# A change to a kernel

A Trainium2 kernel in raw Bass. Each change is traced through the code before it is run; then its result is given, and at the end why.

## The inputs

The reference program's inputs, by name, type and shape:

~~~text
L0_attn_x: float32 [8, 512, 128]
L0_attn_wq: float32 [128, 128]
L0_attn_wk: float32 [128, 128]
L0_attn_wv: float32 [128, 128]
L0_attn_wo: float32 [128, 128]
L0_attn_norm1_w: float32 [128]
L0_attn_norm2_w: float32 [128]
L0_attn_w1: float32 [512, 128]
L0_attn_w2: float32 [128, 512]
L0_attn_w3: float32 [512, 128]
L0_ffn_w1_w: float32 [512, 128]
L0_ffn_w1_s: float32 [512]
L0_ffn_w2_w: float32 [512, 128]
L0_ffn_w2_s: float32 [512]
L0_ffn_h1_w: float32 [512, 512]
L0_ffn_h1_s: float32 [512]
L0_ffn_h2_w: float32 [512, 512]
L0_ffn_h2_s: float32 [512]
L0_ffn_w3_w: float32 [128, 512]
L0_ffn_w3_s: float32 [128]
~~~

## The kernel

This version passes the check below. Parts that the changes do not touch are left out, as marked.

~~~python
from contextlib import ExitStack
import concourse.bass as bass
from concourse import mybir
F32 = mybir.dt.float32
F32R = mybir.dt.float32r
BF16 = mybir.dt.bfloat16
I32 = mybir.dt.int32
ALU = mybir.AluOpType
ACT = mybir.ActivationFunctionType
AX_X = mybir.AxisListType.X
P = 128
B, S, D = 8, 512, 128
NT = S // P
HID = 512
KC = HID // P
# ... lines 16 to 21 left out
HI, LO = 0, 1
EXACT_W = [(HI, HI), (HI, LO)]
ALL4 = [(HI, HI), (LO, HI), (LO, LO), (HI, LO)]
SPLIT3 = [(HI, HI), (LO, HI), (HI, LO)]
# ... lines 26 to 28 left out
class BankPlan:
    def __init__(self, uses, banks):
        self.uses, self.banks, self.n = uses, banks, len(uses)
        self.index = {name: i for i, (name, _) in enumerate(uses)}
        assert len(self.index) == self.n
        self.per = {e: sum(r == e for _, r in uses) for e in ("act", "dve")}
    def bank(self, name):
        return self.banks[self.index[name] % len(self.banks)]
    def filled(self, it, name):
        return it * self.n + (self.index[name] + 1)
    def read(self, it, name):
        i = self.index[name]
        who = self.uses[i][1]
        return it * self.per[who] + (self.per[who] + sum(r == who for _, r in self.uses[:i + 1]))
    def last_user(self, it, name):
        i = self.index[name] % len(self.banks)
        before = [k for k in range(self.index[name]) if k % len(self.banks) == i]
        if before:
            k = before[-1]
            return self.uses[k][1], self.read(it, self.uses[k][0])
        k = [k for k in range(self.n) if k % len(self.banks) == i][-1]
# ... lines 50 to 56 stand in the diff
    for layer in ("h1", "h2"):
        uses += [((layer, j, c), "act") for j in range(2) for c in range(KC)]
    uses += [(("y", j), "act") for j in range(2)]
# ... lines 60 to 72 stand in the diff
        last = pe.matmul(out, weights(k, w), data(k, d), start=(n == 0), stop=(n == len(order) - 1))
    return last
class Ffn:
    NSLOT = 4
    def __init__(self, nc, sb, sem, psum, constants, weights, plan, inner):
        self.nc, self.psum, self.plan = nc, psum, plan
        self.w, self.fw = constants, weights
        self.xn = sb("xn", [P, 2, NT, D], F32)
        self.xT = sb("xT", [P, 2, 2, S], F32R)
        self.g = sb("g", [P, self.NSLOT, S], F32)
        self.hf = sb("hf", [P, self.NSLOT, S], F32)
        self.H = sb("H", [P, 2, 2, KC, 2, S], F32R)
        self.yT = sb("yT", [P, 2, S], F32)
        self.stats = sb("stats", [P, 2, NT, 6], F32)
        self.mv = sb("mv", [P, 2, NT, 2], F32)
        self.var = sb("var", [P, 2, NT], F32)
        self.rstd = sb("rstd", [P, 2, NT], F32)
        self.spare = sb("spare", [P, 4], F32)
        self.filled = sem("banks_filled")
# ... lines 92 to 97 stand in the diff
        self.per = self.first + 6 * KC
        self.norms = 2 if inner else 1
    def read_sem(self, who):
        return self.act_read if who == "act" else self.dve_read
    def slot(self, layer, j, c):
        base = {"ia": 0, "a": self.first, "h1": self.first + 2 * KC, "h2": self.first + 4 * KC}[layer]
        return base + KC * j + c
    def bank(self, name):
        return self.psum[:, self.plan.bank(name), :]
    def norm_count(self, it, which, j):
        return (it * self.norms + which) * 2 + (j + 1)
    def pool_rstd(self, pool, it, which, j, mean_square):
        n = self.norm_count(it, which, j)
        pool.wait_ge(self.moments, n)
        steps = (n - 1) * 3
        if mean_square:
            self.nc.gpsimd.tensor_tensor(self.rstd[:, j], self.mv[:, j, :, 0], self.mv[:, j, :, 0],
                                         ALU.mult).then_inc(self.pool_step, 1)
            pool.wait_ge(self.pool_step, steps + 1)
            self.nc.gpsimd.tensor_tensor(self.var[:, j], self.mv[:, j, :, 1], self.rstd[:, j],
                                         ALU.add).then_inc(self.pool_step, 1)
            pool.wait_ge(self.pool_step, steps + 2)
            self.nc.gpsimd.tensor_tensor(self.var[:, j], self.var[:, j], self.w.eps[:, :],
                                         ALU.add).then_inc(self.pool_step, 1)
        else:
            self.nc.gpsimd.tensor_tensor(self.var[:, j], self.mv[:, j, :, 1], self.w.eps[:, :],
                                         ALU.add).then_inc(self.pool_step, 3)
        pool.wait_ge(self.pool_step, steps + 3)
        self.nc.gpsimd.tensor_tensor(self.rstd[:, j], self.var[:, j], self.w.minus_half[:, 0:NT],
                                     ALU.pow).then_inc(self.rstd_ready, 1)
    def dve_moments(self, dve, j, src):
        for i in range(NT):
            last = self.nc.vector.bn_stats(self.stats[:, j, i], src[:, i, :])
        last.then_inc(self.stats_ready, 1)
    def dve_aggregate(self, dve, j):
        for i in range(NT):
            last = self.nc.vector.bn_aggr(self.mv[:, j, i], self.stats[:, j, i])
        last.then_inc(self.moments, 1)
    def dve_normalise(self, dve, it, which, j, src, subtract_mean):
        n = self.norm_count(it, which, j)
        dve.wait_ge(self.rstd_ready, n)
        for i in range(NT):
            if subtract_mean:
                last = self.nc.vector.tensor_scalar(self.xn[:, j, i], src[:, i, :], self.mv[:, j, i, 0:1],
                                                    self.rstd[:, j, i:i + 1], ALU.subtract, ALU.mult)
            else:
# ... lines 144 to 178 stand in the diff
    def pe_hidden(self, pe, it, j, layer, before, w, src, parts):
        for c in range(KC):
            bank = self.pe_bank(pe, it, (layer, j, c))
            order = [(k, wp, dp) for k in range(KC) for wp, dp in parts]
            for n, (k, wp, dp) in enumerate(order):
                if c == 0 and n % len(parts) == 0:
                    pe.wait_ge(self.lo_ready, it * self.per + self.slot(before, j, k) + 1)
                last = pe.matmul(bank, w[:, wp, k, c * P:(c + 1) * P], self.H[:, j, src, k, dp],
                                 start=(n == 0), stop=(n == len(order) - 1))
            last.then_inc(self.filled, 1)
    def pe_out(self, pe, it, j, name, before, w, src, parts):
        bank = self.pe_bank(pe, it, (name, j))
        order = [(k, wp, dp) for k in range(KC) for wp, dp in parts]
        for n, (k, wp, dp) in enumerate(order):
            if n % len(parts) == 0:
                pe.wait_ge(self.lo_ready, it * self.per + self.slot(before, j, k) + 1)
            last = pe.matmul(bank, w[:, wp, k, :], self.H[:, j, src, k, dp],
                             start=(n == 0), stop=(n == len(order) - 1))
        last.then_inc(self.filled, 1)
    def pe_transpose_out(self, pe, it, j, name, yname):
        bank = self.pe_bank(pe, it, (name, j))
        pe.wait_ge(self.act_read, self.plan.read(it, (yname, j)))
        for i in range(NT):
# ... lines 202 to 210 stand in the diff
                act.wait_ge(self.filled, self.plan.filled(it, (aname, j, c)))
                kw = {} if scale is None else {"scale": scale[:, c:c + 1]}
                act.activation(self.g[:, idx % self.NSLOT], self.bank((aname, j, c)), ACT.Silu,
                               **kw).then_inc(self.act_read, 1)
            if c > 0:
                idx = self.slot(aname, j, c - 1)
                uname = "iu" if aname == "ia" else "u"
                act.wait_ge(self.dve_read, self.plan.read(it, (uname, j, c - 1)))
                act.activation(self.H[:, j, dst, c - 1, HI], self.hf[:, idx % self.NSLOT],
                               ACT.Copy).then_inc(self.hi_ready, 1)
    def act_hidden(self, act, it, j, layer, scale, dst):
        for c in range(KC):
            idx = self.slot(layer, j, c)
            act.wait_ge(self.filled, self.plan.filled(it, (layer, j, c)))
            act.activation(self.H[:, j, dst, c, HI], self.bank((layer, j, c)), ACT.Gelu,
                           scale=scale[:, c:c + 1]).then_inc(self.hi_ready, 1)
            self.act_slot_free(act, it, idx)
            act.activation(self.g[:, idx % self.NSLOT], self.bank((layer, j, c)), ACT.Gelu,
                           scale=scale[:, c:c + 1]).then_inc(self.act_read, 1)
    def act_out(self, act, it, j, name, scale):
# ... lines 231 to 238 stand in the diff
                    dve.wait_ge(self.lo_ready, it * self.per + idx - self.NSLOT + 1)
                dve.wait_ge(self.act_read, self.plan.read(it, (aname, j, c)))
                dve.wait_ge(self.filled, self.plan.filled(it, (uname, j, c)))
                slot = idx % self.NSLOT
                s = 1.0 if scale is None else scale[:, c:c + 1]
                self.nc.vector.scalar_tensor_tensor(self.hf[:, slot], self.bank((uname, j, c)), s, self.g[:, slot],
                                                    ALU.mult, ALU.mult).then_inc(self.dve_read, 1)
            if c > 0:
                idx = self.slot(aname, j, c - 1)
                dve.wait_ge(self.hi_ready, it * self.per + idx + 1)
                self.nc.vector.tensor_tensor(self.H[:, j, dst, c - 1, LO], self.hf[:, idx % self.NSLOT],
                                             self.H[:, j, dst, c - 1, HI].bitcast(F32),
                                             ALU.subtract).then_inc(self.lo_ready, 1)
    def dve_hidden(self, dve, it, j, layer, dst):
        for c in range(KC):
            idx = self.slot(layer, j, c)
            dve.wait_ge(self.act_read, self.plan.read(it, (layer, j, c)))
            self.nc.vector.tensor_tensor(self.H[:, j, dst, c, LO], self.g[:, idx % self.NSLOT],
                                         self.H[:, j, dst, c, HI].bitcast(F32),
                                         ALU.subtract).then_inc(self.lo_ready, 1)
# ... lines 259 to 278 stand in the diff
            self.act_first(act, it, j, "a", w.scale[:, 0], 0)
        for j in range(2):
            self.act_hidden(act, it, j, "h1", w.scale[:, 2], 1)
        for j in range(2):
            self.act_hidden(act, it, j, "h2", w.scale[:, 3], 0)
        for j in range(2):
            self.act_out(act, it, j, "y", w.half_s3[:, 0:1])
# ... lines 286 to 296 left out
def attention_uses(last):
    def maxima(g, units):
        return [(("max", g, u), "dve") for u in units]
    def following(uses):
        return [] if last else uses
    uses = following([(("hT",), "dve")] + [(("qkv", i), "dve") for i in range(NT)]
# ... lines 303 to 324 left out
        self.wa = sb("wa", [P, 2, 4 * D], F32R)
# ... lines 326 to 340 left out
        self.spare = sb("spare", [P, 1], F32)
# ... lines 342 to 354 left out
class Attention:
    def __init__(self, nc, bufs, psum, w, x, y2, plan, sem, shared, first):
        self.nc, self.t, self.psum, self.w, self.x, self.y2, self.plan = nc, bufs, psum, w, x, y2, plan
        self.first = first
        self.ext_loaded, self.m_loaded = shared
        self.s_filled = sem("filled")
        self.s_act_read = sem("act_read")
        self.s_dve_read = sem("dve_read")
        self.s_stats_ready = sem("stats_ready")
        self.s_moments = sem("moments")
# ... lines 365 to 382 left out
    def bank(self, name):
        return self.psum[:, self.plan.bank(name), :]
    def pe_bank(self, pe, b, name):
        who, value = self.plan.last_user(b, name)
        pe.wait_ge(self.s_act_read if who == "act" else self.s_dve_read, value)
        return self.bank(name)
    def dve_moments(self, dve, b, s):
        for i in range(NT):
            last = self.nc.vector.bn_stats(self.t.stats[:, i], self.x[:, s, i, :])
        last.then_inc(self.s_stats_ready, 1)
    def dve_aggregate(self, dve, b):
        for i in range(NT):
            last = self.nc.vector.bn_aggr(self.t.mv[:, i], self.t.stats[:, i])
        last.then_inc(self.s_moments, 1)
    def pool_factors(self, pool, b):
# ... lines 398 to 400 left out
        g.tensor_tensor(t.small[:, 0], var, self.w.eps[:, :], ALU.add).then_inc(self.s_pool_step, 1)
# ... lines 402 to 404 left out
        g.tensor_tensor(t.small[:, 1], var, t.rstd[:, :], ALU.mult).then_inc(self.s_pool_step, 1)
# ... lines 406 to 413 left out
    def dve_normalise(self, dve, b, s):
        t = self.t
        dve.wait_ge(self.s_factors, b + 1)
        for i in range(NT):
            last = self.nc.vector.tensor_scalar(t.hn[:, i], self.x[:, s, i, :], t.mv[:, i, 0:1], t.both[:, i:i + 1],
                                                ALU.subtract, ALU.mult)
        last.then_inc(self.s_hn_ready, 1)
# ... lines 421 to 426 left out
        bank = self.pe_bank(pe, b, ("hT",))
# ... lines 428 to 431 left out
    def act_hT(self, act, b):
        act.wait_ge(self.s_filled, self.plan.filled(b, ("hT",)))
        act.activation(self.t.hT[:, HI], self.bank(("hT",)), ACT.Copy,
                       scale=self.w.norms[:, 0:1]).then_inc(self.s_hT_hi, 1)
    def dve_hT(self, dve, b):
        t, bank, weight = self.t, self.bank(("hT",)), self.w.norms[:, 0:1]
# ... lines 438 to 444 left out
        bank = self.pe_bank(pe, b, ("qkv", i))
# ... lines 446 to 541 left out
        bank = self.pe_bank(pe, b, ("mT", g)).bitcast(BF16)
# ... lines 543 to 557 left out
    def pieces(self, u):
# ... lines 559 to 610 left out
    def act_context(self, act, b, g):
        act.wait_ge(self.s_ctx, b * NG + (g + 5))
        act.activation(self.t.ctxs[:, g % 2], self.psum[:, CTX_BANK, :], ACT.Copy).then_inc(self.s_ctx_read, 1)
    def pe_ctxT(self, pe, b, g):
        bank = self.pe_bank(pe, b, ("ctxT", g))
# ... lines 616 to 619 left out
    def dve_ctxT(self, dve, b, g):
        t, v = self.t, self.nc.vector
        ctx = self.bank(("ctxT", g)).rearrange("p (i h c) -> p i h c", i=NT, h=HG)
        dve.wait_ge(self.s_filled, self.plan.filled(b, ("ctxT", g)))
        v.reciprocal(t.recip[:, g % 2], ctx[:, :, :, DK]).then_inc(self.s_recips, 1)
        dve.wait_ge(self.s_recips, b * NG + (g + 1))
        v.tensor_tensor(t.ctxn[:, :, HG * g:HG * (g + 1), :], ctx[:, :, :, 0:DK],
                        t.recip[:, g % 2].unsqueeze(3).to_broadcast([P, NT, HG, DK]),
                        ALU.mult).then_inc(self.s_dve_read, 1)
    def pe_cT(self, pe, b):
        bank = self.pe_bank(pe, b, ("cT",))
        pe.wait_ge(self.s_dve_read, self.plan.read(b, ("ctxT", NG - 1)))
# ... lines 632 to 635 left out
    def act_cT(self, act, b):
        act.wait_ge(self.s_filled, self.plan.filled(b, ("cT",)))
        act.activation(self.t.cT[:, HI], self.bank(("cT",)), ACT.Copy).then_inc(self.s_cT_hi, 1)
    def dve_cT(self, dve, b):
        t, bank = self.t, self.bank(("cT",))
# ... lines 641 to 643 left out
    def pe_wo(self, pe, b):
        t = self.t
        bank = self.pe_bank(pe, b, ("wo",))
        pe.wait_ge(self.s_dve_read, self.plan.read(b, ("cT",)))
        product(pe, bank, lambda k, p: t.wa[:, p, 3 * D:4 * D], lambda k, p: t.cT[:, p], 1,
                SPLIT3).then_inc(self.s_filled, 1)
    def act_wo(self, act, b):
        act.wait_ge(self.s_filled, self.plan.filled(b, ("wo",)))
        act.activation(self.t.aT[:, :], self.bank(("wo",)), ACT.Copy).then_inc(self.s_act_read, 1)
    def pe_attn(self, pe, b):
        bank = self.pe_bank(pe, b, ("attn",))
        pe.wait_ge(self.s_act_read, self.plan.read(b, ("wo",)))
# ... lines 656 to 658 left out
    def dve_attn(self, dve, b, s):
        dve.wait_ge(self.s_filled, self.plan.filled(b, ("attn",)))
        y2, xs = (v[:, s].rearrange("p i d -> p (i d)") for v in (self.y2, self.x))
        self.nc.vector.tensor_tensor(y2, y2, self.bank(("attn",)), ALU.add).then_inc(self.s_dve_read, 1)
        dve.wait_ge(self.s_dve_read, self.plan.read(b, ("attn",)))
        self.nc.vector.tensor_tensor(xs, xs, y2, ALU.add).then_inc(self.s_x_done, 1)
class FfnWeights:
    def __init__(self, nc, sb, sem, drams):
        self.nc = nc
        self.w1, self.w2 = sb("w1", [P, 2, HID], F32R), sb("w2", [P, 2, HID], F32R)
        self.h1, self.h2 = sb("h1", [P, 2, KC, HID], F32R), sb("h2", [P, 2, KC, HID], F32R)
# ... lines 670 to 674 left out
        self.pieces = [(w12[0], raw12[:, 0], self.w1), (w12[1], raw12[:, 1], self.w2),
                       (h[0].rearrange("(k p) o -> p k o", p=P), rawh[0][:, :, :], self.h1),
                       (h[1].rearrange("(k p) o -> p k o", p=P), rawh[1][:, :, :], self.h2),
                       (w3.rearrange("(k p) o -> p k o", p=P), raw3[:, :, :], self.w3)]
        self.loaded = [sem(f"w_loaded{n}") for n in range(len(self.pieces))]
        self.hi_done, self.lo_done = sem("w_hi_done"), sem("w_lo_done")
    def sp_load(self, sp, which):
        for n in which:
            src, raw, _ = self.pieces[n]
            sp.dma_start(raw, src).then_inc(self.loaded[n], 16)
# ... lines 685 to 689 left out
    def dve_lo(self, dve, which):
        for n in which:
            _, raw, split = self.pieces[n]
            dve.wait_ge(self.hi_done, n + 1)
            self.nc.vector.tensor_tensor(split[:, LO], raw, split[:, HI].bitcast(F32),
                                         ALU.subtract).then_inc(self.lo_done, 1)
def bass_macaron(nc, x_in, ffn_w12, ffn_h, ffn_w3, ffn_scales, ffn_s3, attn_qkvo, attn_w13, attn_w2,
                 attn_norms, tables, out):
    half = B // 2
    with ExitStack() as ctx:
        def sem(name):
            return ctx.enter_context(nc.semaphore(name))
        def keep(name, shape, dt):
            return ctx.enter_context(nc.sbuf_tensor(name, shape, dt))
        class Constants:
            scale = keep("scale", [P, 4, KC], F32)
            half_s3 = keep("half_s3", [P, 1], F32)
            norms = keep("norms", [P, 2], F32)
# ... lines 708 to 713 left out
        flag = keep("flag", [1, 1], I32)
        x = keep("x", [P, B, NT, D], F32)
        y2 = keep("y2", [P, B, NT, D], F32)
        psum = ctx.enter_context(nc.psum_tensor("psum", [P, 8, S], F32))
        drams = (ffn_w12, ffn_h, ffn_w3)
        with ExitStack() as scope:
            def sb(name, shape, dt):
# ... lines 721 to 727 stand in the diff
            const_loaded, const_set, w_sum = sem("const_loaded"), sem("const_set"), sem("w_sum")
            sums_added, flag_sum, flag_ready = sem("sums_added"), sem("flag_sum"), sem("flag_ready")
            pieces = list(range(5))
            def x_view(lo, hi):
                return x_in[lo:hi].rearrange("b (i p) d -> p b i d", p=P)
            with nc.Block() as block:
                @block.sync
                def _(sp):
# ... lines 736 to 739 left out
                    sp.dma_start(w.scale[:, :, :], ffn_scales).then_inc(const_loaded, 16)
                    sp.dma_start(w.half_s3[:, :], ffn_s3).then_inc(const_loaded, 16)
                    sp.dma_start(w.norms[:, :], attn_norms).then_inc(const_loaded, 16)
# ... lines 743 to 750 left out
                def _(act):
                    act.sem_inc(f.act_read, plan.per["act"])
                    fw.act_hi(act, pieces)
                    act.wait_ge(const_set, 1)
                    for n, (_, raw, split) in enumerate(fw.pieces):
                        act.wait_ge(fw.lo_done, n + 1)
                        act.activation(raw, split[:, LO].bitcast(F32), ACT.Abs,
                                       accum_out=lo_sums[:, n:n + 1]).then_inc(w_sum, 1)
                    act.wait_ge(const_set, 2)
                    with act.Fori(0, half) as it:
                        f.act_outer(act, it)
# ... lines 762 to 767 stand in the diff
                    nc.vector.memset(ones[:, :], 1.0).then_inc(const_set, 1)
                    dve.wait_ge(x_loaded[0], 16)
                    for j in range(2):
                        f.dve_moments(dve, j, x[:, j])
                    for j in range(2):
                        dve.wait_ge(f.stats_ready, j + 1)
                        f.dve_aggregate(dve, j)
                    fw.dve_lo(dve, pieces)
                    for j in range(2):
                        f.dve_normalise(dve, 0, 0, j, x[:, j], True)
                    dve.wait_ge(const_loaded, 64)
                    nc.vector.tensor_scalar(w.half_s3[:, :], w.half_s3[:, :], 0.5, None,
                                            ALU.mult).then_inc(const_set, 1)
                    dve.wait_ge(w_sum, len(pieces))
                    nc.vector.tensor_reduce(lo_sums[:, 7:8], lo_sums[:, 0:5], AX_X,
                                            ALU.add).then_inc(sums_added, 1)
# ... lines 784 to 812 stand in the diff
                    pair(half - 1, None)
                @block.tensor
                def _(pe):
                    pe.wait_ge(const_loaded, 64)
                    pe.wait_ge(sums_added, 1)
                    pe.matmul(psum[0:1, 0, 0:1], lo_sums[:, 7:8], ones[:, :], start=True,
# ... lines 819 to 830 stand in the diff
            bufs = AttentionBuffers(sb)
            raw = sb("raw", [P, 4 * D], F32)
            raw_mask = sb("raw_mask", [P, P], F32)
            shared = sem("ext_loaded"), sem("m_loaded")
            loads = EXT_DMAS * 16
            def attention(prefix, uses, first):
                return Attention(nc, bufs, psum, w, x, y2, BankPlan(uses, RING),
                                 lambda n: sem(prefix + n), shared, first)
# ... lines 839 to 842 left out
            with nc.Block() as block:
# ... lines 844 to 861 left out
                def _(act):
                    act.sem_inc(a.s_act_read, a.plan.per["act"])
                    act.wait_ge(wa_loaded, 16)
                    act.activation(bufs.wa[:, HI], raw[:, :], ACT.Copy).then_inc(wa_hi, 1)
# ... lines 866 to 872 left out
                def _(dve):
                    v = nc.vector
                    dve.sem_inc(a.s_dve_read, a.plan.per["dve"])
# ... lines 876 to 895 left out
                    v.tensor_tensor(bufs.wa[:, LO], raw[:, :], bufs.wa[:, HI].bitcast(F32),
                                    ALU.subtract).then_inc(wa_lo, 1)
# ... lines 898 to 1054 left out
            def attention_block(a, n, last):
# ... lines 1056 to 1062 left out
                with nc.Block() as block:
                    @block.sync
                    def _(sp):
                        if not last:
                            all_sequences(sp, lambda b, par, _: a.sp_ext(sp, b, 1 - par))
                        sp.wait_ge(shared[1], (a.first + n) * NG * 32 + (0 if last else 64))
                    @block.gpsimd
                    def _(pool):
                        pool.sem_inc(a.s_masks, 1)
                        pool.sem_inc(a.s_factors, 1)
                        all_sequences(pool, lambda b, par, stats: pool_body(pool, a, b, last, stats))
                    @block.scalar
                    def _(act):
                        act.sem_inc(a.s_act_read, a.plan.per["act"])
                        act.sem_inc(a.s_exps, 2)
                        act.sem_inc(a.s_ctx_read, 1)
                        all_sequences(act, lambda b, par, _: act_body(act, a, b, par, last))
                    @block.vector
                    def _(dve):
                        dve.sem_inc(a.s_dve_read, a.plan.per["dve"])
                        all_sequences(dve, lambda b, par, stats: dve_body(dve, a, b, par, last, stats))
                    @block.tensor
                    def _(pe):
                        pe.sem_inc(a.s_ctx, NG)
                        all_sequences(pe, lambda b, par, _: pe_body(pe, a, b, par, last))
            attention_block(a2, B - 1, last=False)
            attention_block(a3, 1, last=True)
        with ExitStack() as scope:
            def sb(name, shape, dt):
# ... lines 1092 to 1098 stand in the diff
            raw = [f.g[:, n] for n in range(3)]
            i_loaded = [sem3(f"i_loaded{n}") for n in range(3)]
            i_hi, i_lo, stored = sem3("i_hi"), sem3("i_lo"), sem3("stored")
            w2i = iw[2][:, :, :].rearrange("p n (k o) -> p n k o", k=KC)
            pieces = list(range(5))
            out_pairs = out.rearrange("(n j) (i p) d -> n p j i d", j=2, p=P)
            x_pairs = x[:, :, :, :].rearrange("p (n j) i d -> p n j i d", j=2)
            with nc.Block() as block:
                @block.sync
                def _(sp):
                    for n in range(2):
                        sp.dma_start(raw[n], attn_w13[n]).then_inc(i_loaded[n], 16)
                    sp.dma_start(raw[2].rearrange("p (k o) -> p k o", k=KC),
                                 attn_w2.rearrange("(k p) o -> p k o", p=P)).then_inc(i_loaded[2], 16)
                    fw.sp_load(sp, pieces)
                    with sp.Fori(0, half) as it:
                        sp.wait_ge(f.dve_read, plan.read(it, ("yT", 1)))
                        sp.dma_start(out_pairs[it], x_pairs[:, it]).then_inc(stored, 16)
# ... lines 1117 to 1127 stand in the diff
                    for n in range(3):
                        act.wait_ge(i_loaded[n], 16)
# ... lines 1130 to 1200 stand in the diff
                        loop(EXACT_W)
def kernel(**inputs):
    import numpy as np
    import concourse.bacc as bacc
    from concourse.bass_utils import run_bass_kernel_spmd
# ... lines 1206 to 1238 left out
~~~

## The check

Each version is built for the chip and then run in the instruction-level simulator with its race detector on. The run must end, and the outputs must be finite and agree with the reference within bounds. A version can fail by a data race, a semaphore race, a deadlock, NaN or inf, wrong values, a read of memory that it has not written, or a refusal by the build. The simulator fills memory that was never written with NaN and refuses most reads of bytes that still belong to an earlier tile.

## Change 1, to the kernel above

~~~diff
--- before.py
+++ after.py
@@ -50,7 +50,7 @@
         who = self.uses[k][1]
         return who, it * self.per[who] + sum(r == who for _, r in self.uses[:k + 1])
 def ffn_uses():
-    uses = [(("xT", j), "dve") for j in range(2)]
+    uses = []
     for j in range(2):
         for c in range(KC):
             uses += [(("a", j, c), "act"), (("u", j, c), "dve")]
@@ -60,13 +60,12 @@
     uses += [(("yT", j), "dve") for j in range(2)]
     return uses
 def inner_ffn_uses():
-    uses = [(("iT", j), "dve") for j in range(2)]
-    for j in range(2):
-        for c in range(KC):
-            uses += [(("ia", j, c), "act"), (("iu", j, c), "dve")]
-    uses += [(("iy", j), "act") for j in range(2)]
-    uses += [(("iyT", j), "dve") for j in range(2)]
-    return uses
+    def first(j, chunks):
+        return [use for c in chunks for use in ((("ia", j, c), "act"), (("iu", j, c), "dve"))]
+    return (first(0, range(KC)) + first(1, range(2)) + [(("iy", 0), "act")] + first(1, [2])
+            + [(("iyT", 0), "dve")] + first(1, [3]) + [(("iy", 1), "act"), (("iyT", 1), "dve")])
+RING8 = list(range(6))
+T_BANK = 6
 def product(pe, out, weights, data, chunks, parts):
     order = [(k, w, d) for k in range(chunks) for w, d in parts]
     for n, (k, w, d) in enumerate(order):
@@ -92,6 +91,7 @@
         self.act_read, self.dve_read = sem("act_read"), sem("dve_read")
         self.hi_ready, self.lo_ready = sem("hi_ready"), sem("lo_ready")
         self.xn_ready, self.xT_hi = sem("xn_ready"), sem("xT_hi")
+        self.xT_filled, self.xT_read = sem("xT_filled"), sem("xT_read")
         self.stats_ready, self.moments = sem("stats_ready"), sem("moments")
         self.pool_step, self.rstd_ready = sem("pool_step"), sem("rstd_ready")
         self.first = 2 * KC if inner else 0
@@ -144,35 +144,37 @@
                 last = self.nc.vector.tensor_scalar(self.xn[:, j, i], src[:, i, :],
                                                     self.rstd[:, j, i:i + 1], None, ALU.mult)
         last.then_inc(self.xn_ready, 1)
-    def dve_split_xT(self, dve, it, which, j, name, weight):
+    def dve_split_xT(self, dve, it, which, j, weight):
         n = self.norm_count(it, which, j)
-        dve.wait_ge(self.filled, self.plan.filled(it, (name, j)))
-        bank = self.bank((name, j))
+        dve.wait_ge(self.xT_filled, n)
+        bank = self.psum[:, T_BANK + j, :]
         if weight is None:
             self.nc.vector.tensor_copy(self.xT[:, j, HI], bank).then_inc(self.xT_hi, 1)
             dve.wait_ge(self.xT_hi, n)
             self.nc.vector.tensor_tensor(self.xT[:, j, LO], bank, self.xT[:, j, HI].bitcast(F32),
-                                         ALU.subtract).then_inc(self.dve_read, 1)
+                                         ALU.subtract).then_inc(self.xT_read, 1)
         else:
             self.nc.vector.tensor_scalar(self.xT[:, j, HI], bank, weight, None,
                                          ALU.mult).then_inc(self.xT_hi, 1)
             dve.wait_ge(self.xT_hi, n)
             self.nc.vector.scalar_tensor_tensor(self.xT[:, j, LO], bank, weight, self.xT[:, j, HI].bitcast(F32),
-                                                ALU.mult, ALU.subtract).then_inc(self.dve_read, 1)
+                                                ALU.mult, ALU.subtract).then_inc(self.xT_read, 1)
     def pe_bank(self, pe, it, name):
         who, value = self.plan.last_user(it, name)
         pe.wait_ge(self.read_sem(who), value)
         return self.bank(name)
-    def pe_transpose_in(self, pe, it, which, j, name):
-        bank = self.pe_bank(pe, it, (name, j))
-        pe.wait_ge(self.xn_ready, self.norm_count(it, which, j))
+    def pe_transpose_in(self, pe, it, which, j):
+        n = self.norm_count(it, which, j)
+        bank = self.psum[:, T_BANK + j, :]
+        pe.wait_ge(self.xT_read, n)
+        pe.wait_ge(self.xn_ready, n)
         for i in range(NT):
             last = pe.transpose(bank[:, i * P:(i + 1) * P], self.xn[:, j, i, :], self.w.ident[:, :])
-        last.then_inc(self.filled, 1)
-    def pe_first(self, pe, it, j, tname, aname, uname, wa, wu, parts):
-        pe.wait_ge(self.dve_read, self.plan.read(it, (tname, j)))
-        for c in range(KC):
-            for name, w in ((aname, wa), (uname, wu)):
+        last.then_inc(self.xT_filled, 1)
+    def pe_first(self, pe, it, which, j, names, weights, parts, chunks=range(KC)):
+        pe.wait_ge(self.xT_read, self.norm_count(it, which, j) + 2)
+        for c in chunks:
+            for name, w in zip(names, weights):
                 bank = self.pe_bank(pe, it, (name, j, c))
                 product(pe, bank, lambda k, p: w[:, p, c * P:(c + 1) * P],
                         lambda k, p: self.xT[:, j, p], 1, parts).then_inc(self.filled, 1)
@@ -202,9 +204,10 @@
             last = pe.transpose(bank[:, i * P:(i + 1) * P], self.yT[:, j, i * P:(i + 1) * P], self.w.ident[:, :])
         last.then_inc(self.filled, 1)
     def act_slot_free(self, act, it, idx):
-        act.wait_ge(self.lo_ready, it * self.per + idx - self.NSLOT + 1) if idx >= self.NSLOT else None
-    def act_first(self, act, it, j, aname, scale, dst):
-        for c in range(KC + 1):
+        if idx >= self.NSLOT:
+            act.wait_ge(self.lo_ready, it * self.per + (idx - self.NSLOT + 1))
+    def act_first(self, act, it, j, aname, scale, dst, steps=range(KC + 1)):
+        for c in steps:
             if c < KC:
                 idx = self.slot(aname, j, c)
                 self.act_slot_free(act, it, idx)
@@ -231,8 +234,8 @@
         act.wait_ge(self.filled, self.plan.filled(it, (name, j)))
         kw = {} if scale is None else {"scale": scale}
         act.activation(self.yT[:, j], self.bank((name, j)), ACT.Copy, **kw).then_inc(self.act_read, 1)
-    def dve_first(self, dve, it, j, aname, uname, scale, dst):
-        for c in range(KC + 1):
+    def dve_first(self, dve, it, j, aname, uname, scale, dst, steps=range(KC + 1)):
+        for c in steps:
             if c < KC:
                 idx = self.slot(aname, j, c)
                 if idx >= self.NSLOT:
@@ -259,20 +262,43 @@
     def dve_add(self, dve, it, j, name, x):
         dve.wait_ge(self.filled, self.plan.filled(it, (name, j)))
         self.nc.vector.tensor_tensor(x, x, self.bank((name, j)), ALU.add).then_inc(self.dve_read, 1)
-    def pe_outer(self, pe, it, parts):
-        w, which = self.fw, self.norms - 1
-        for j in range(2):
-            self.pe_transpose_in(pe, it, which, j, "xT")
-        for j in range(2):
-            self.pe_first(pe, it, j, "xT", "a", "u", w.w1, w.w2, parts)
+    def pe_outer_first(self, pe, it, j, parts):
+        which = self.norms - 1
+        self.pe_first(pe, it, which, j, ("a", "u"), (self.fw.w1, self.fw.w2), parts)
+    def pe_outer_rest(self, pe, it, parts, following):
+        w = self.fw
         for j in range(2):
             self.pe_hidden(pe, it, j, "h1", "a", w.h1, 0, parts)
         for j in range(2):
             self.pe_hidden(pe, it, j, "h2", "h1", w.h2, 1, parts)
+        if following is not None:
+            for j in range(2):
+                self.pe_transpose_in(pe, following, 0, j)
         for j in range(2):
             self.pe_out(pe, it, j, "y", "h2", w.w3, 0, parts)
         for j in range(2):
             self.pe_transpose_out(pe, it, j, "yT", "y")
+    def dve_outer_rest(self, dve, it, x, following, src, weight, subtract_mean):
+        if following is not None:
+            for j in range(2):
+                self.dve_moments(dve, j, src[:, following * 2 + j])
+        self.dve_hidden(dve, it, 0, "h1", 1)
+        if following is not None:
+            dve.wait_ge(self.stats_ready, self.norm_count(following, 0, 1))
+        self.dve_hidden(dve, it, 1, "h1", 1)
+        if following is not None:
+            for j in range(2):
+                self.dve_aggregate(dve, j)
+        self.dve_hidden(dve, it, 0, "h2", 0)
+        if following is not None:
+            for j in range(2):
+                self.dve_normalise(dve, following, 0, j, src[:, following * 2 + j], subtract_mean)
+        self.dve_hidden(dve, it, 1, "h2", 0)
+        if following is not None:
+            for j in range(2):
+                self.dve_split_xT(dve, following, 0, j, weight)
+        for j in range(2):
+            self.dve_add(dve, it, j, "yT", x[:, it * 2 + j].rearrange("p i d -> p (i d)"))
     def act_outer(self, act, it):
         w = self.w
         for j in range(2):
@@ -721,7 +747,7 @@
                 return scope.enter_context(nc.sbuf_tensor("b1_" + name, shape, dt))
             def sem1(name):
                 return sem("b1_" + name)
-            plan = BankPlan(ffn_uses(), list(range(8)))
+            plan = BankPlan(ffn_uses(), RING8)
             fw = FfnWeights(nc, sb, sem1, drams)
             f = Ffn(nc, sb, sem1, psum, w, fw, plan, inner=False)
             x_loaded = [sem(f"x_loaded{n}") for n in range(2)]
@@ -762,6 +788,7 @@
                 @block.vector
                 def _(dve):
                     dve.sem_inc(f.dve_read, plan.per["dve"])
+                    dve.sem_inc(f.xT_read, 2)
                     nc.vector.memset(w.minus_half[:, :], -0.5)
                     nc.vector.memset(w.eps[:, :], EPS)
                     nc.vector.memset(lo_sums[:, :], 0.0)
@@ -784,29 +811,12 @@
                     dve.wait_ge(flag_sum, 1)
                     nc.vector.tensor_scalar(flag[:, :], psum[0:1, 0, 0:1], 0.0, None,
                                             ALU.not_equal).then_inc(flag_ready, 1)
+                    for j in range(2):
+                        f.dve_split_xT(dve, 0, 0, j, None)
                     def pair(it, following):
                         for j in range(2):
-                            f.dve_split_xT(dve, it, 0, j, "xT", None)
-                        for j in range(2):
                             f.dve_first(dve, it, j, "a", "u", w.scale[:, 1], 0)
-                        if following is not None:
-                            for j in range(2):
-                                f.dve_moments(dve, j, x[:, following * 2 + j])
-                        f.dve_hidden(dve, it, 0, "h1", 1)
-                        if following is not None:
-                            dve.wait_ge(f.stats_ready, f.norm_count(following, 0, 1))
-                        f.dve_hidden(dve, it, 1, "h1", 1)
-                        if following is not None:
-                            for j in range(2):
-                                f.dve_aggregate(dve, j)
-                        f.dve_hidden(dve, it, 0, "h2", 0)
-                        if following is not None:
-                            for j in range(2):
-                                f.dve_normalise(dve, following, 0, j, x[:, following * 2 + j], True)
-                        f.dve_hidden(dve, it, 1, "h2", 0)
-                        for j in range(2):
-                            xs = x[:, it * 2 + j].rearrange("p i d -> p (i d)")
-                            f.dve_add(dve, it, j, "yT", xs)
+                        f.dve_outer_rest(dve, it, x, following, x, None, True)
                     dve.wait_ge(x_loaded[1], 16)
                     with dve.Fori(0, half - 1) as it:
                         pair(it, it + 1)
@@ -819,12 +829,20 @@
                               stop=True).then_inc(flag_sum, 1)
                     pe.wait_ge(flag_ready, 1)
                     has_lo = pe.value_load(flag[0:1, 0:1])
+                    def pair(it, following, parts):
+                        for j in range(2):
+                            f.pe_outer_first(pe, it, j, parts)
+                        f.pe_outer_rest(pe, it, parts, following)
+                    def loop(parts):
+                        with pe.Fori(0, half - 1) as it:
+                            pair(it, it + 1, parts)
+                        pair(half - 1, None, parts)
+                    for j in range(2):
+                        f.pe_transpose_in(pe, 0, 0, j)
                     with pe.If(has_lo != 0):
-                        with pe.Fori(0, half) as it:
-                            f.pe_outer(pe, it, ALL4)
+                        loop(ALL4)
                     with pe.Else():
-                        with pe.Fori(0, half) as it:
-                            f.pe_outer(pe, it, EXACT_W)
+                        loop(EXACT_W)
         with ExitStack() as scope:
             def sb(name, shape, dt):
                 return scope.enter_context(nc.sbuf_tensor("b2_" + name, shape, dt))
@@ -1092,7 +1110,7 @@
                 return scope.enter_context(nc.sbuf_tensor("b3_" + name, shape, dt))
             def sem3(name):
                 return sem("b3_" + name)
-            plan = BankPlan(inner_ffn_uses() + ffn_uses(), list(range(8)))
+            plan = BankPlan(inner_ffn_uses() + ffn_uses(), RING8)
             fw = FfnWeights(nc, sb, sem3, drams)
             f = Ffn(nc, sb, sem3, psum, w, fw, plan, inner=True)
             iw = [sb(f"iw{n}", [P, 2, HID], F32R) for n in range(3)]
@@ -1117,11 +1135,15 @@
                     sp.wait_ge(stored, 16 * half)
                 @block.gpsimd
                 def _(pool):
-                    with pool.Fori(0, half) as it:
-                        for j in range(2):
-                            f.pool_rstd(pool, it, 0, j, mean_square=True)
+                    for j in range(2):
+                        f.pool_rstd(pool, 0, 0, j, mean_square=True)
+                    with pool.Fori(0, half - 1) as it:
                         for j in range(2):
                             f.pool_rstd(pool, it, 1, j, mean_square=False)
+                        for j in range(2):
+                            f.pool_rstd(pool, it + 1, 0, j, mean_square=True)
+                    for j in range(2):
+                        f.pool_rstd(pool, half - 1, 1, j, mean_square=False)
                 @block.scalar
                 def _(act):
                     act.sem_inc(f.act_read, plan.per["act"])
@@ -1130,71 +1152,94 @@
                         act.activation(iw[n][:, HI], raw[n], ACT.Copy).then_inc(i_hi, 1)
                     fw.act_hi(act, pieces)
                     with act.Fori(0, half) as it:
-                        for j in range(2):
-                            f.act_first(act, it, j, "ia", None, 0)
-                        for j in range(2):
-                            f.act_out(act, it, j, "iy", None)
+                        f.act_first(act, it, 0, "ia", None, 0)
+                        f.act_first(act, it, 1, "ia", None, 0, range(0, 3))
+                        f.act_out(act, it, 0, "iy", None)
+                        f.act_first(act, it, 1, "ia", None, 0, range(3, KC + 1))
+                        f.act_out(act, it, 1, "iy", None)
                         f.act_outer(act, it)
                 @block.vector
                 def _(dve):
                     dve.sem_inc(f.dve_read, plan.per["dve"])
+                    dve.sem_inc(f.xT_read, 2)
                     def split_weights():
                         for n in range(3):
                             dve.wait_ge(i_hi, n + 1)
                             nc.vector.tensor_tensor(iw[n][:, LO], raw[n], iw[n][:, HI].bitcast(F32),
                                                     ALU.subtract).then_inc(i_lo, 1)
-                        fw.dve_lo(dve, pieces)
+                    def aggregate(it, which, j):
+                        dve.wait_ge(f.stats_ready, f.norm_count(it, which, j))
+                        nc.vector.memset(f.spare[:, j:j + 1], 0.0)
+                        f.dve_aggregate(dve, j)
+                    def flat(v):
+                        return v.rearrange("p i d -> p (i d)")
+                    def pair(it, following):
+                        def first(j, steps):
+                            f.dve_first(dve, it, j, "ia", "iu", None, 0, steps)
+                        def add(j):
+                            f.dve_add(dve, it, j, "iyT", flat(x[:, it * 2 + j]))
+                        def moments(j):
+                            dve.wait_ge(f.dve_read, plan.read(it, ("iyT", j)))
+                            nc.vector.memset(f.spare[:, 2 + j:3 + j], 0.0)
+                            f.dve_moments(dve, j, x[:, it * 2 + j])
+                        first(0, range(KC + 1))
+                        first(1, range(0, 3))
+                        add(0)
+                        first(1, [3])
+                        moments(0)
+                        first(1, [4])
+                        aggregate(it, 1, 0)
+                        f.dve_normalise(dve, it, 1, 0, x[:, it * 2], True)
+                        add(1)
+                        moments(1)
+                        aggregate(it, 1, 1)
+                        f.dve_split_xT(dve, it, 1, 0, None)
+                        f.dve_normalise(dve, it, 1, 1, x[:, it * 2 + 1], True)
+                        f.dve_first(dve, it, 0, "a", "u", w.scale[:, 1], 0, range(KC))
+                        f.dve_split_xT(dve, it, 1, 1, None)
+                        f.dve_first(dve, it, 0, "a", "u", w.scale[:, 1], 0, [KC])
+                        f.dve_first(dve, it, 1, "a", "u", w.scale[:, 1], 0)
+                        f.dve_outer_rest(dve, it, x, following, y2, w.norms[:, 1:2], False)
+                    for j in range(2):
+                        f.dve_moments(dve, j, y2[:, j])
+                    for j in range(2):
+                        aggregate(0, 0, j)
                     split_weights()
-                    with dve.Fori(0, half) as it:
-                        for j in range(2):
-                            f.dve_moments(dve, j, y2[:, it * 2 + j])
-                        for j in range(2):
-                            dve.wait_ge(f.stats_ready, f.norm_count(it, 0, j))
-                            nc.vector.memset(f.spare[:, j:j + 1], 0.0)
-                            f.dve_aggregate(dve, j)
-                        for j in range(2):
-                            f.dve_normalise(dve, it, 0, j, y2[:, it * 2 + j], False)
-                        for j in range(2):
-                            f.dve_split_xT(dve, it, 0, j, "iT", w.norms[:, 1:2])
-                        for j in range(2):
-                            f.dve_first(dve, it, j, "ia", "iu", None, 0)
-                        for j in range(2):
-                            f.dve_add(dve, it, j, "iyT", x[:, it * 2 + j].rearrange("p i d -> p (i d)"))
-                        dve.wait_ge(f.dve_read, plan.read(it, ("iyT", 1)))
-                        nc.vector.memset(f.spare[:, 0:1], 0.0)
-                        for j in range(2):
-                            f.dve_moments(dve, j, x[:, it * 2 + j])
-                        for j in range(2):
-                            dve.wait_ge(f.stats_ready, f.norm_count(it, 1, j))
-                            nc.vector.memset(f.spare[:, 2 + j:3 + j], 0.0)
-                            f.dve_aggregate(dve, j)
-                        for j in range(2):
-                            f.dve_normalise(dve, it, 1, j, x[:, it * 2 + j], True)
-                        for j in range(2):
-                            f.dve_split_xT(dve, it, 1, j, "xT", None)
-                        for j in range(2):
-                            f.dve_first(dve, it, j, "a", "u", w.scale[:, 1], 0)
-                        for layer, dst in (("h1", 1), ("h2", 0)):
-                            for j in range(2):
-                                f.dve_hidden(dve, it, j, layer, dst)
-                        for j in range(2):
-                            f.dve_add(dve, it, j, "yT", x[:, it * 2 + j].rearrange("p i d -> p (i d)"))
+                    for j in range(2):
+                        f.dve_normalise(dve, 0, 0, j, y2[:, j], False)
+                    for j in range(2):
+                        f.dve_split_xT(dve, 0, 0, j, w.norms[:, 1:2])
+                    fw.dve_lo(dve, pieces)
+                    with dve.Fori(0, half - 1) as it:
+                        pair(it, it + 1)
+                    pair(half - 1, None)
                 @block.tensor
                 def _(pe):
+                    def pair(it, following, parts):
+                        def first(j, chunks):
+                            f.pe_first(pe, it, 0, j, ("ia", "iu"), (iw[0], iw[1]), SPLIT3, chunks)
+                        first(0, range(KC))
+                        first(1, range(2))
+                        f.pe_out(pe, it, 0, "iy", "ia", w2i, 0, SPLIT3)
+                        first(1, [2])
+                        f.pe_transpose_out(pe, it, 0, "iyT", "iy")
+                        first(1, [3])
+                        f.pe_out(pe, it, 1, "iy", "ia", w2i, 0, SPLIT3)
+                        f.pe_transpose_out(pe, it, 1, "iyT", "iy")
+                        f.pe_transpose_in(pe, it, 1, 0)
+                        pe.wait_ge(fw.lo_done, len(pieces))
+                        f.pe_outer_first(pe, it, 0, parts)
+                        f.pe_transpose_in(pe, it, 1, 1)
+                        f.pe_outer_first(pe, it, 1, parts)
+                        f.pe_outer_rest(pe, it, parts, following)
                     def loop(parts):
-                        with pe.Fori(0, half) as it:
-                            for j in range(2):
-                                f.pe_transpose_in(pe, it, 0, j, "iT")
-                            for j in range(2):
-                                f.pe_first(pe, it, j, "iT", "ia", "iu", iw[0], iw[1], SPLIT3)
-                            for j in range(2):
-                                f.pe_out(pe, it, j, "iy", "ia", w2i, 0, SPLIT3)
-                            for j in range(2):
-                                f.pe_transpose_out(pe, it, j, "iyT", "iy")
-                            f.pe_outer(pe, it, parts)
+                        with pe.Fori(0, half - 1) as it:
+                            pair(it, it + 1, parts)
+                        pair(half - 1, None, parts)
+                    has_lo = pe.value_load(flag[0:1, 0:1])
+                    for j in range(2):
+                        f.pe_transpose_in(pe, 0, 0, j)
                     pe.wait_ge(i_lo, 3)
-                    pe.wait_ge(fw.lo_done, len(pieces))
-                    has_lo = pe.value_load(flag[0:1, 0:1])
                     with pe.If(has_lo != 0):
                         loop(ALL4)
                     with pe.Else():
~~~

### Trace

1. Hunks in order.
- `ffn_uses` loses ("xT", j): 36 uses remain.
- `inner_ffn_uses` is rebuilt with chunks of j=1 interleaved with iy and iyT: 20 uses. `RING8` holds banks 0 to 5, and `T_BANK = 6`.
- `Ffn` gains semaphores `xT_filled` and `xT_read`.
- `dve_split_xT` and `pe_transpose_in` move to banks 6 and 7 and to those semaphores, and `pe_first` to `xT_read`.
- `act_slot_free` is rewritten. `act_first` and `dve_first` gain `steps`.
- `pe_outer` is split in two, and `dve_outer_rest` is new; both prefetch the following pair.
- b1: ring, priming of `xT_read` by 2, splits hoisted on DVE, transposes hoisted on PE.
- b3: ACT order, DVE order and PE order all change, with a peeled last trip on Pool, DVE and PE.

2. Banks. Does a ring of 6 divide wrongly into 56 uses in b3? `bank` uses `index % 6` alone, so the bank of a name is the same every trip. `last_user` takes the last k of the same residue, with the previous trip's count. For b1, a(0,0) at index 0 follows index 30. For b3, index 0 follows index 54. The wrap is consistent with no need for divisibility.

3. Transposes in b1. n for (it 0, j 0) is 1, and DVE primes `xT_read` to 2, so `pe.wait_ge(self.xT_read, 1)` passes. The split raises it to 3, which is what `pe_first` waits for (n + 2). For j=1 these are 2 and 4. On trip 1, n=3: bank 6 is rewritten only after count 3, the split of (0,0). In the last pair `following` is None and nothing is owed. The flag matmul uses bank 0, and PE waits `flag_ready` before a(0,0) refills it.

4. Could the following split overwrite `xT` while `pe_first` still reads it? DVE does the split after `dve_hidden(..., "h2", 0)` for both j. Those wait on ACT reads of banks filled by later PE matmuls, and matmuls complete in program order by the Trainium skill's TensorE page. No overlap. The `xn` rewrite comes after `xT_filled` was waited on for the previous transpose, so that closes too.

5. Does prefetch lock up? PE needs `xn_ready` of the following pair after its h2 matmuls. DVE normalises after h2 of j=0, which needs only PE and ACT work already issued. DVE's split waits for transposes that PE issues before `pe_out`, and `pe_out` waits on `lo_ready`, already produced. The cycle does not form. The Pool code of b1 is left out; its order cannot be read here.

6. Counts in b3, inner part. Index list: ia/iu(0,0..3) are 0 to 7, ia(1,0) 8, iu(1,0) 9, ia(1,1) 10, iu(1,1) 11, iy0 12, ia(1,2) 13, iu(1,2) 14, iyT0 15, ia(1,3) 16, iu(1,3) 17, iy1 18, iyT1 19. Each engine must perform its increments in this order, because `read` and `filled` are pure positions.
- PE: first(0), first(1, 0..1), iy0, first(1,[2]), iyT0, first(1,[3]), iy1, iyT1. This matches the list.
- DVE: first(0), first(1, range(0,3)) reads iu(1,0), iu(1,1), iu(1,2), then `add(0)`, then iu(1,3), then `add(1)`. The list has iu(1,2), iyT0, iu(1,3), iyT1. This matches.

7. ACT, same question. `f.act_first(act, it, 1, "ia", None, 0, range(0, 3))` runs c = 0, 1, 2. Each c < KC does the Silu with `.then_inc(self.act_read, 1)`. So ia(1,0) is read 5, ia(1,1) read 6 and ia(1,2) read 7. Only then comes `f.act_out(act, it, 0, "iy", None)`, read 8. The plan has iy0 as the 7th ACT use and ia(1,2) as the 8th. The two are swapped. From c=3 on (ia(1,3) 9th, iy1 10th) they agree again.

8. Who waits on those two values? ACT per trip is 10 inner plus 26 outer, 36, and `act_read` is primed to 36.
- `dve_first` for c=2 waits `plan.read(it, ("ia", 1, 2))` = 36 + 8 = 44 at it=0. That arrives after iy0, later than needed, which is safe for data.
- `pe_transpose_out` has `pe.wait_ge(self.act_read, self.plan.read(it, (yname, j)))` = 36 + 7 = 43. That is met by the Silu of ia(1,2), before `yT[:, 0]` is written by the Copy of iy0.

9. Does the late DVE wait deadlock? Before iy0 ACT waits for iu(1,1) on `dve_read`, a DVE read of step c=1, and `filled` 13 for iy0. PE issues ia(1,2) after iy0, with no wait on DVE's iu(1,2). All can advance, so no lock there.

10. Does another wait order the transpose after the iy0 Copy? PE after iy0's matmuls: ia(1,2) on bank 1 waits for index 7 (iu(0,3)); iu(1,2) on bank 2 waits for index 8 (ia(1,0)); iyT0 on bank 3 waits for index 9 (iu(1,0)). None is an ACT count beyond 43. `lo_ready` waits of `pe_out` concern j=0 chunks. So nothing orders `pe.transpose(..., self.yT[:, 0, ...])` after the ACT write. After 43, ACT still owes the HI Copy of c=1, which may wait on DVE, and then the whole Copy into `yT`; PE owes only the iu(1,2) product. PE may read before or during the write. On trip 0, `yT` of b3 has no earlier writer; on later trips it holds the outer y of the previous pair.

11. The reuse of iy0's bank: index 18 (iy1) is on bank 0 and waits for iy0's value 43 too. By then PE has waited `lo_ready` of ia(1,3), and DVE's iu(1,2) had waited 44. That use closes.

12. Remaining b3 places. Pool's order (0,0),(0,1), then (it,1,·), (it+1,0,·) matches `norm_count` 1, 2, 3, 4, 5, 6. `moments(j)` waits for `add(j)` on `dve_read`. `aggregate` waits `stats_ready`. `pe_transpose_in(it,1,0)` needs `xT_read` 3, and the two earlier splits made it 4. `raw` shares `g` slots 0 to 2, and ACT's first `g` write needs matmuls that PE issues after `pe.wait_ge(i_lo, 3)`. ACT slots: idx 6 waits lo of idx 2, produced in DVE's first(0). None fails.

13. Weighing. The b1 block is sound on the printed lines. The certain fault is in b3's first trip: PE transposes `yT[:, 0]` on an `act_read` count that ia(1,2) meets, unordered with ACT's write of that buffer. A detector reports this on any schedule. Stale or unwritten contents leading to NaN or wrong values are its consequence, and rank behind it. The forecast is a data race on `yT` between ACT and PE.

Verdict before the run: it fails with a data race (chance of passing: 4 in 100).

### Result

The version failed with a data race.

~~~text
RaceCondition: Single-core race (core 0)
READ(b3_yT) without proper synchronization with prior op WRITE(b3_yT) which is Activation instruction #577, but this READ is only synchronized with Activation instructions through #575.
Prior Instruction I-7297 : ACT Activation wait:S[b3_banks_filled]>=R[Activation_tmp_7294] out=[dt.float32@b3_yT_set:[[1024, 128], [1, 512]]] in=[dt.float32@psum_set:[[4096, 128], [1, 512]], 0, 1, 0] func=ActivationFunctionType.Copy  update:S[b3_act_read]++1
Current Instruction I-9753 :  PE Matmult wait:S[b3_act_read]>=R[PE_tmp_9750] out=[dt.float32@psum_set+1536:[[4096, 128], [1, 128]]] in=[dt.float32@ident_set:[[128, 128], [1, 128]], dt.float32@b3_yT_set:[[1024, 128], [1, 128]]] start_tensor_calc=True stop_tensor_calc=True is_transpose=True tile_size=(128, 128) tile_position=(0, 0) 
~~~

## Trying a fix

Steps 7, 8 and 10 found it: WRITE(b3_yT), Activation #577, is the Copy of iy0; the reading Matmult I-9753 is synchronized only through #575. ACT must issue iy0 seventh and ia(1,2) eighth, as the plan, PE and DVE already assume, so its step ranges are split at 2.

~~~diff
--- before.py
+++ after.py
@@ -1154,7 +1154,7 @@
                     with act.Fori(0, half) as it:
                         f.act_first(act, it, 0, "ia", None, 0)
-                        f.act_first(act, it, 1, "ia", None, 0, range(0, 3))
+                        f.act_first(act, it, 1, "ia", None, 0, range(0, 2))
                         f.act_out(act, it, 0, "iy", None)
-                        f.act_first(act, it, 1, "ia", None, 0, range(3, KC + 1))
+                        f.act_first(act, it, 1, "ia", None, 0, range(2, KC + 1))
                         f.act_out(act, it, 1, "iy", None)
                         f.act_outer(act, it)
~~~

Count 43 now comes from the Copy of iy0 and 44 from the Silu of ia(1,2), so the transpose follows the write. The total stays 36 per trip. The Copy waits only for PE, whose iy0 product needs the finished chunks of j=0, so no cycle forms; DVE's iu(1,2) waits for 44, which ACT reaches next. The HI Copy of c=1 merely moves after iy0. The remaining risk is a later fault that the first one hid. Chance of passing: 88 in 100.

The patched version passed the check.

The run confirms that the two changed lines clear the reported race and that no later fault shows in the simulator; the patched version was not run on a chip. It cures the fault: ACT now increments in list order, with no wait added. It keeps the interleaving and gives up only the issue of ia(1,2)'s Silu and the HI Copy of c=1 ahead of the iy0 Copy. The printed lines show no other place to mend.

## Why change 1 failed

The rule comes from the code: `BankPlan.read` turns a position in the list into a count, and that count stands for the named use only where the engine increments in list order. Before the change `inner_ffn_uses` listed every ia before both iy, and ACT ran all of `act_first` before `act_out`, so the two orders agreed.

A chip is exposed too. The Trainium skill's architecture page says engines synchronize only through semaphores, and none orders this pair, so the transpose can take stale or half-written `yT`.

The trace in hindsight. The forecast was right, by the true cause. Step 7 decided it, and steps 8 and 10 followed the count to the unordered read.

Step 11 is false: "By then PE has waited `lo_ready` of ia(1,3)". In `pe_out` the first matmul of iy1, at k=0, waits only for `slot(before, j, 0) + 1`, which is 5 on trip 0. DVE produces that in its step c=1, before its 44 wait. Nothing then orders the first write of bank 0 after ACT's read of iy0, because value 43 there too is met by the Silu. That is a second open race on the printed lines (not run as a separate case). The patched version does not have it, since 43 now follows the iy0 Copy.

Step 5 left b1's Pool order open; the pass of the patched version closes that doubt for the simulator.

To carry over. When a shared list of uses is interleaved anew and waits are computed from positions in it, write out each engine's increments in issue order beside its positions in the list. For every swapped pair, follow each wait on the earlier count, including the first matmul that refills a bank.
